# A change to a kernel

A Trainium2 kernel in raw Bass. Each change is traced through the code before it is run; then its result is given, and at the end why.

## The inputs

The reference program's inputs, by name, type and shape:

~~~text
x: float32 [8, 128, 128]
ctx_1024: float32 [8, 128, 128]
fside_BxSxS2_0: float32 [8, 128, 128]
mask_1x1xSxS2_ic1: int32 [1, 1, 128, 128]
mask_1x1xSxS2_ik0: int32 [1, 1, 128, 128]
L0_attn_gamma: float32 [128]
L0_attn_beta: float32 [128]
L0_attn_w_qkv: float32 [384, 128]
L0_xattn_Wk: float32 [128, 128]
L0_xattn_bk: float32 [128]
L0_xattn_Wv: float32 [128, 128]
L0_xattn_bv: float32 [128]
L0_xattn_Wo: float32 [128, 128]
L0_xattn_bo: float32 [128]
L0_xattn_gammas: float32 [16, 1, 1]
L0_ffn_w1: float32 [512, 128]
L0_ffn_b1: float32 [512]
L0_ffn_w2: float32 [128, 512]
L0_ffn_b2: float32 [128]
L1_attn_Wq: float32 [128, 1024]
L1_attn_Wk: float32 [128, 1024]
L1_attn_Wv: float32 [128, 1024]
L1_attn_W_pre_th: float32 [16, 16]
L1_attn_W_post_th: float32 [16, 16]
L1_attn_mem_k: float32 [16, 4, 64]
L1_attn_mem_v: float32 [16, 4, 64]
L1_attn_head_scale_params: float32 [1, 16, 1, 1]
L1_attn_Wg: float32 [128, 1024]
L1_attn_bg: float32 [1024]
L1_attn_Wo: float32 [1024, 128]
L1_xattn_Wq: float32 [128, 128]
L1_xattn_bq: float32 [128]
L1_xattn_Wk: float32 [128, 128]
L1_xattn_bk: float32 [128]
L1_xattn_Wv: float32 [128, 128]
L1_xattn_bv: float32 [128]
L1_xattn_Wo: float32 [128, 128]
L1_xattn_bo: float32 [128]
L1_ffn_attn_mask: bool [512, 512]
L1_ffn_Wg: float32 [128, 16]
L1_ffn_Wq: float32 [16, 128, 64]
L1_ffn_bq: float32 [16, 64]
L1_ffn_Wkv: float32 [16, 128, 128]
L1_ffn_bkv: float32 [16, 128]
L1_ffn_Wo: float32 [16, 64, 128]
L1_ffn_bo: float32 [128]
L1_ffn_ln_g: float32 [128]
L1_ffn_ln_b: float32 [128]
L2_attn_in_w: float32 [128, 512]
L2_attn_in_b: float32 [512]
L2_attn_conv_w: float32 [4, 1, 256]
L2_attn_conv_b: float32 [256]
L2_attn_A: float32 [256, 16]
L2_attn_Dp: float32 [256]
L2_attn_B_w: float32 [256, 16]
L2_attn_B_b: float32 [16]
L2_attn_C_w: float32 [256, 16]
L2_attn_C_b: float32 [16]
L2_attn_dt_w: float32 [256, 256]
L2_attn_dt_b: float32 [256]
L2_attn_out_w: float32 [256, 128]
L2_attn_out_b: float32 [128]
L2_xattn_w_q: float32 [128, 128]
L2_xattn_b_q: float32 [128]
L2_xattn_w_k: float32 [128, 128]
L2_xattn_b_k: float32 [128]
L2_xattn_w_v: float32 [128, 128]
L2_xattn_b_v: float32 [128]
L2_xattn_w_o: float32 [128, 128]
L2_xattn_b_o: float32 [128]
L2_ffn_w_gate: float32 [384, 128]
L2_ffn_w_up: float32 [384, 128]
L2_ffn_w_down: float32 [128, 384]
L3_attn_Wq: float32 [128, 128]
L3_attn_bq: float32 [128]
L3_attn_Wk: float32 [128, 128]
L3_attn_bk: float32 [128]
L3_attn_Wv: float32 [128, 128]
L3_attn_bv: float32 [128]
L3_attn_Wo: float32 [128, 128]
L3_attn_bo: float32 [128]
L3_xattn_Wq: float32 [128, 128]
L3_xattn_bq: float32 [128]
L3_xattn_Wk: float32 [128, 128]
L3_xattn_bk: float32 [128]
L3_xattn_Wv: float32 [128, 128]
L3_xattn_bv: float32 [128]
L3_xattn_Wo: float32 [128, 128]
L3_xattn_bo: float32 [128]
L3_xattn_prefix_k: float32 [16, 10, 8]
L3_xattn_prefix_v: float32 [16, 10, 8]
L3_ffn_Ws1: float32 [128, 64]
L3_ffn_Ws2: float32 [64, 128]
L3_ffn_W1: float32 [8, 128, 64]
L3_ffn_W2: float32 [8, 64, 128]
L3_ffn_Wr: float32 [128, 8]
~~~

## The kernel

This version passes the check below. Parts that the changes do not touch are left out, as marked.

~~~python
from contextlib import ExitStack
import numpy as np
import concourse.bass as bass
from concourse import mybir
F32, BF16, F16, F8, I32 = (mybir.dt.float32, mybir.dt.bfloat16, mybir.dt.float16,
                           mybir.dt.float8e4, mybir.dt.int32)
ALU = mybir.AluOpType
ACT = mybir.ActivationFunctionType
AX = mybir.AxisListType
LAYERS = 12
CLEAR_BEFORE = (2, 5, 8)
B, S, D = 8, 128, 128
H, DH = 16, 8
HH = 4
HALF = 8
# ... lines 16 to 28 left out
class Scope:
    sems = []
    def __init__(self, nc, name):
        self.nc, self.name, self.stack = nc, name, ExitStack()
# ... lines 33 to 36 left out
    def sb(self, name, shape, dt=F32):
        return self.stack.enter_context(self.nc.sbuf_tensor(f"{self.name}_{name}", shape, dt))
    def ps(self, name, shape, dt=F32):
        return self.stack.enter_context(self.nc.psum_tensor(f"{self.name}_{name}", shape, dt))
    def sem(self, name):
        sem = self.nc.alloc_semaphore(f"{self.name}_{name}")
        Scope.sems.append(sem)
        return sem
# ... lines 45 to 48 left out
def inverse_root(pool, cm, var, out, eps_set, out_set, count):
    n = out.shape[1]
    pool.tensor_tensor(out, var, cm.eps[:, 0:n], ALU.add).then_inc(eps_set, 1)
    pool.wait_ge(eps_set, count)
    pool.tensor_tensor(out, out, cm.minus_half[:, 0:n], ALU.pow).then_inc(out_set, 1)
# ... lines 54 to 57 left out
def bcast_last(ap, n):
    return ap.unsqueeze(2).broadcast_to([ap.shape[0], ap.shape[1], n])
# ... lines 60 to 82 left out
def offsets():
    at, spans, n = {}, {}, 0
    for seg, items in COLS.items():
        first = n
# ... lines 87 to 95 left out
class LayerNorm:
    def __init__(self, sc):
        self.r = sc.sb("ln_r", [128, D])
        self.stats = sc.sb("ln_stats", [128, 6])
        self.mv = sc.sb("ln_mv", [128, 2])
        self.rstd = sc.sb("ln_rstd", [128, 1])
        self.xn = sc.sb("ln_xn", [128, D])
        self.y_read = sc.sem("ln_y_read")
        self.step = sc.sem("ln_step")
        self.var_set = sc.sem("ln_var_set")
        self.eps_set = sc.sem("ln_eps_set")
        self.rstd_set = sc.sem("ln_rstd_set")
        self.xn_set = sc.sem("ln_xn_set")
        self.xT_mm = sc.sem("ln_xT_mm")
        self.xT_set = sc.sem("ln_xT_set")
        self.x_stored = sc.sem("ln_x_stored")
    def dve_stats(self, dve, nc, cm, y, b):
        after(dve, self.xn_set, b)
        nc.vector.tensor_tensor(self.r[:], y, cm.x[:, b, :], ALU.add).then_inc(self.y_read, 1)
        dve.wait_ge(self.y_read, b + 1)
        nc.vector.bn_stats(self.stats[:], self.r[:]).then_inc(self.step, 1)
        cm.stand_alone(dve)
        dve.wait_ge(self.step, b + 1)
        nc.vector.bn_aggr(self.mv[:], self.stats[:]).then_inc(self.var_set, 1)
    def dve_scale(self, dve, nc, cm, b):
        dve.wait_ge(self.rstd_set, b + 1)
        after(dve, self.xT_mm, b)
        after(dve, self.x_stored, b)
        nc.vector.tensor_scalar(self.xn[:], self.r[:], self.mv[:, 0:1], self.rstd[:], ALU.subtract,
                                ALU.mult).then_inc(self.xn_set, 1)
    def pe_transpose(self, nc, pe, cm, out, b):
        pe.wait_ge(self.xn_set, b + 1)
        after(pe, self.xT_set, b)
        nc.tensor.transpose(out, self.xn[:], cm.ident).then_inc(self.xT_mm, 1)
    def act_copy(self, act, nc, cm, out, b):
        act.wait_ge(self.xT_mm, b + 1)
        nc.scalar.activation(cm.xT[:, b, :], out, ACT.Copy).then_inc(self.xT_set, 1)
    def pool_store(self, pool, cm, b):
        pool.wait_ge(self.var_set, b + 1)
# ... lines 135 to 140 stand in the diff
        r = sc.sb("r", [128, B, D])
        stats, mv, rstd = sc.sb("stats", [128, B, 6]), sc.sb("mv", [128, B, 2]), sc.sb("rstd", [128, B])
        r_set, stats_set, mv_set, eps_set, rstd_set, xn_set, xT_mm, xT_set = (
            sc.sem(n) for n in ("r_set", "stats_set", "mv_set", "eps_set", "rstd_set", "xn_set", "xT_mm", "xT_set"))
        halves = [slice(0, PART), slice(PART, B)]
        with nc.Block() as block:
            @block.vector
            def _(dve):
                for n, half in enumerate(halves):
                    nc.vector.tensor_tensor(r[:, half, :], y[:, half, :], cm.x[:, half, :], ALU.add).then_inc(r_set, 1)
                    dve.wait_ge(r_set, n + 1)
                    for b in range(half.start, half.stop):
                        nc.vector.bn_stats(stats[:, b, :], r[:, b, :]).then_inc(stats_set, 1)
                    for b in range(half.start, half.stop):
                        dve.wait_ge(stats_set, b + 1)
                        nc.vector.bn_aggr(mv[:, b, :], stats[:, b, :]).then_inc(mv_set, 1)
                for n, half in enumerate(halves):
                    dve.wait_ge(rstd_set, n + 1)
                    for b in range(half.start, half.stop):
                        nc.vector.tensor_scalar(cm.x[:, b, :], r[:, b, :], mv[:, b, 0:1], rstd[:, b:b + 1],
                                                ALU.subtract, ALU.mult).then_inc(xn_set, 1)
            @block.gpsimd
            def _(pool):
                for n, half in enumerate(halves):
                    pool.wait_ge(mv_set, PART * (n + 1))
                    inverse_root(pool, cm, mv[:, half, 1], rstd[:, half], eps_set, rstd_set, n + 1)
            @block.tensor
            def _(pe):
                for b in range(B):
                    pe.wait_ge(xn_set, b + 1)
                    nc.tensor.transpose(nT_ps[:, b, :], cm.x[:, b, :], cm.ident).then_inc(xT_mm, 1)
            @block.scalar
            def _(act):
                for n, half in enumerate(halves):
                    act.wait_ge(xT_mm, PART * (n + 1))
                    nc.scalar.activation(cm.xT[:, half, :], nT_ps[:, half, :], ACT.Copy).then_inc(xT_set, 1)
def attention(nc, cm, name, kv="x", bias=False, mask=None, project=True, rope=False, prefix=False, src="x"):
    xT = cm.xnT if src == "xn" else cm.xT
    kvT = cm.ctxT if kv == "ctx" else xT
    scale = DH ** -0.5
    steps = 5 if prefix else 4
    w = lambda n: cm.col(f"{name}_{n}")
    with Scope(nc, name) as sc:
# ... lines 184 to 188 left out
        v_ps, y_ps, oT_ps, nT_ps = (row_bank[:, n * D:(n + 1) * D] for n in range(4))
# ... lines 190 to 228 left out
        with nc.Block() as block:
            @block.gpsimd
            def _(pool):
                for n in range(2):
                    pool.memset(v[n][:], 0.0).then_inc(zero_set, 1)
                for n in range(2):
                    pool.wait_ge(zero_set, n + 1)
                    pool.memset(v[n][:, :, DH:DH + 1], 1.0).then_inc(consts_set, 1)
                if project:
                    cm.need(pool, name)
                    pool.tensor_tensor(cm.x[:], cm.x[:], bcast_mid(w("bo"), B), ALU.add).then_inc(skip_set, 1)
                for b in range(B):
                    ln.pool_store(pool, cm, b)
            @block.tensor
            def _(pe):
# ... lines 244 to 256 left out
                def score(b):
                    pe.wait_ge(qk_set, b + 1)
                    after(pe, diff_set, 2 * b)
                    bank = lambda g: scores[:, g // 2, HH * (g % 2):HH * (g % 2) + HH, :]
# ... lines 261 to 515 left out
def distance_attention(nc, cm, name, kv="x", bias=False, mask=None, project=True, rope=False,
              prefix=False, distance=False, src="x"):
    xT = cm.xnT if src == "xn" else cm.xT
    kvT = cm.ctxT if kv == "ctx" else xT
    scale = DH ** -0.5
# ... lines 521 to 526 left out
        v_ps, y_ps = bankC[:, 0:D], bankC[:, D:2 * D]
        oT_ps, nT_ps = bankD[:, 0:D], bankD[:, D:2 * D]
# ... lines 529 to 571 left out
        oT_mm, oT_set, y_mm = sc.sem("oT_mm"), sc.sem("oT_set"), sc.sem("y_mm")
# ... lines 573 to 1012 left out
def quantized_ffn(nc, cm):
# ... lines 1014 to 1016 left out
    with Scope(nc, name) as sc:
        h_ps = [sc.ps(f"h_ps{n}", [128, 512]) for n in range(3)]
        y_ps, nT_ps, b2_ps = sc.ps("y_ps", [128, B, D]), sc.ps("nT_ps", [128, B, S]), sc.ps("b2_ps", [128, 512])
# ... lines 1020 to 1025 left out
        h_mm, h_set, y_mm, y_set = sc.sem("h_mm"), sc.sem("h_set"), sc.sem("y_mm"), sc.sem("y_set")
        with nc.Block() as block:
            @block.vector
            def _(dve):
# ... lines 1030 to 1042 left out
                for half in range(2):
                    part = slice(4 * half, 4 * half + 4)
# ... lines 1045 to 1068 left out
def expert_ffn(nc, cm):
    name = "l3f"
    UNITS = [(half, c) for half in range(2) for c in range(CH3 + 1)]
    with Scope(nc, name) as sc:
        h_ps = [sc.ps(f"h_ps{n}", [128, 512]) for n in range(2)]
        share_ps = [sc.ps(f"share_ps{n}", [128, 512]) for n in range(2)]
        y_ps, nT_ps = sc.ps("y_ps", [128, B, D]), sc.ps("nT_ps", [128, B, S])
# ... lines 1076 to 1087 left out
        with nc.Block() as block:
            @block.tensor
            def _(pe):
# ... lines 1091 to 1102 left out
                def spread(u):
                    half, c = UNITS[u]
                    n = routed(u)
                    if c < CH3:
                        if n >= 2:
                            pe.wait_ge(weighted, n - 1)
                        nc.tensor.matmul(share_ps[n % 2][:], sel[:, 2 * c:2 * c + 2, :].rearrange("p e f -> p (e f)"),
                                         shareT[:, half * 512:half * 512 + 512], start=True,
                                         stop=True).then_inc(spread_mm, 1)
# ... lines 1112 to 1134 left out
            def _(act):
                act.wait_ge(v, LESS_READY)
                nc.scalar.activation(ex[:], ex[:], ACT.Exp).then_inc(exp_set, 1)
                for u, (half, c) in enumerate(UNITS):
                    act.wait_ge(h_mm, u + 1)
                    out = h[rows(c), c, half * 512:half * 512 + 512]
                    nc.scalar.activation(out, h_ps[u % 2][rows(c), :], ACT.Relu).then_inc(relu_set, 1)
                    act.wait_ge(relu_set, u + 1)
                    nc.scalar.activation(out, out, ACT.Square).then_inc(h_set, 1)
            @block.vector
            def _(dve):
                done = [0]
                def step(ins):
                    done[0] += 1
                    ins.then_inc(v, 1)
                    dve.wait_ge(v, done[0])
# ... lines 1151 to 1158 left out
                step(nc.vector.tensor_tensor(ex[:, :, 0:EXPERTS], logit[:], bcast_last(top[:, :, 0], EXPERTS),
                                             ALU.subtract))
                step(nc.vector.tensor_tensor(ex[:, :, EXPERTS], top[:, :, 1], top[:, :, 0], ALU.subtract))
                assert done[0] == LESS_READY
                step(nc.vector.tensor_tensor(high[:], logit[:], bcast_last(top[:, :, 1], EXPERTS), ALU.is_ge))
                dve.wait_ge(exp_set, 1)
                step(nc.vector.tensor_scalar(den[:], ex[:, :, EXPERTS], 1.0, None, ALU.add))
                step(nc.vector.reciprocal(den[:], den[:]))
                step(nc.vector.tensor_tensor(whole[:], ex[:, :, 0:EXPERTS], bcast_last(den[:], EXPERTS), ALU.mult))
# ... lines 1168 to 1171 left out
                step(nc.vector.tensor_copy(shareT[:], nT_ps[0:EXPERTS, :, :].rearrange("p b t -> p (b t)")))
                for u, (half, c) in enumerate(UNITS):
# ... lines 1174 to 1178 left out
                        nc.vector.tensor_tensor(out, out, share_ps[n % 2][:], ALU.mult).then_inc(weighted, 1)
        residual_norm(nc, cm, f"{name}_ln", y_ps, nT_ps)
LESS_READY = 2 + B + 2
SHARES_READY = LESS_READY + 6
CH2 = 3
BLOCK, BLOCKS = 32, 3 * CH2 * 4
ROUND = 1.5 * 2.0 ** 23
# ... lines 1186 to 1303 stand in the diff
    name = "l2a"
    with Scope(nc, name) as sc:
        b_ps, c_ps = sc.ps("b_ps", [128, B * S]), sc.ps("c_ps", [128, B * S])
        acc_ps = [sc.ps(f"acc_ps{c}", [128, B * S]) for c in range(CH)]
        xz = sc.sb("xz", [128, CH, B, S + TAPS - 1])
        gate, conv, act_in = (sc.sb(n, [128, CH, B, S]) for n in ("gate", "conv", "act_in"))
# ... lines 1310 to 1320 left out
        zeroed, mm = sc.sem("zeroed"), sc.sem("mm")
# ... lines 1322 to 1325 left out
        flat = lambda z: z[:].rearrange("p c b t -> p (c b t)")
# ... lines 1327 to 1329 left out
        halves = (slice(0, SPAN), slice(SPAN, 2 * SPAN))
        bx_ps = lambda n: b_ps[:, halves[n % 2]]
        with nc.Block() as block:
            @block.gpsimd
            def _(pool):
                pool.memset(xz[:], 0.0).then_inc(zeroed, 1)
                pool.memset(decay[:], 0.0).then_inc(zeroed, 1)
            @block.tensor
            def _(pe):
                cm.need(pe, name)
                xs = cm.xT[:].rearrange("p b t -> p (b t)")
                for m in range(4):
                    for half in range(2):
                        cols = slice(half * 512, half * 512 + 512)
# ... lines 1344 to 1348 left out
                for m in range(CH):
                    for half in range(2):
                        cols = slice(half * 512, half * 512 + 512)
# ... lines 1352 to 1356 left out
                for half in range(2):
                    cols = slice(half * 512, half * 512 + 512)
# ... lines 1359 to 1405 left out
                for b in range(B):
                    y_ps = b_ps[:, b * D:(b + 1) * D]
# ... lines 1408 to 1413 left out
            def _(act):
# ... lines 1415 to 1442 left out
                def scale_ident(s):
                    after(act, bx_mm, 2 * CH * (s - 1))
                    for b in range(B):
                        last = nc.scalar.activation(diag[:, s % 2, b, :], cm.ident, ACT.Identity,
                                                    scale=bT[:, b, s:s + 1])
                    last.then_inc(diag_set, 1)
                def decays(s, c):
                    k = CH * s + c
                    after(act, hs_set, 2 * (k - 1))
                    nc.scalar.activation(decay[:, k % 2, :, 1:S], dt[:, c, :, 1:S], ACT.Exp,
                                         scale=cm.col("l2a_A")[:, c * ST + s:c * ST + s + 1]).then_inc(decay_set, 1)
# ... lines 1454 to 1470 left out
                def step(ins):
                    done[0] += 1
                    ins.then_inc(v, 1)
                    dve.wait_ge(v, done[0])
# ... lines 1475 to 1547 left out
        gb_ps, nT_ps = sc.ps("gb_ps", [128, 512]), sc.ps("nT_ps", [128, B, S])
        gb = sc.sb("gb", [128, 2, D])
        y = sc.sb("y", [128, B, D])
        stats, mv, rstd = sc.sb("stats", [128, B, 6]), sc.sb("mv", [128, B, 2]), sc.sb("rstd", [128, B])
        gb_mm, gb_set, stats_set, mv_set, eps_set, rstd_set, y_set = (
            sc.sem(n) for n in ("gb_mm", "gb_set", "stats_set", "mv_set", "eps_set", "rstd_set", "y_set"))
        with nc.Block() as block:
            @block.gpsimd
            def _(pool):
                cm.need(pool, "const")
                pool.wait_ge(mv_set, B)
                inverse_root(pool, cm, mv[:, :, 1], rstd[:], eps_set, rstd_set, 1)
            @block.tensor
            def _(pe):
                nc.tensor.matmul(gb_ps[:, 0:2 * D], cm.ones_row, cm.row("l1f_ln"), start=True,
                                 stop=True).then_inc(gb_mm, 1)
# ... lines 1564 to 1587 left out
TCH = H * E1 // 128
ROWS_K = 16
# ... lines 1590 to 1601 left out
def mixed_scores(nc, cm, scores_dram, v_all):
    with Scope(nc, "l1p") as sc:
# ... lines 1604 to 1609 left out
        norm = sc.sb("norm", [128, 2, H])
# ... lines 1611 to 1621 left out
        pair = lambda t, c: t[:, 2 * c:2 * c + 2, :].rearrange("p h e -> p (h e)")
        FILLS = ((0, 3), (3, 3), (6, 2))
        with nc.Block() as block:
            @block.sync
            def _(sp):
                for t, name, sem in ((wq, "l1a_wq", wq_in), (wk, "l1a_wk", wk_in), (wv, "l1a_wv", wv_in)):
                    sp.dma_start(t[:], cm.A[name]).then_inc(sem, 16)
                with sp.Fori(0, B) as b:
                    sp.wait_ge(dots_act, 3 * b + 3)
                    sp.wait_ge(dots_dve, 3 * b + 3)
                    sp.dma_start(scores_dram[b].rearrange("g i j -> i g j"), dots[:]).then_inc(stored, 16)
                sp.wait_ge(stored, 16 * B)
            @block.gpsimd
            def _(pool):
                cm.need(pool, "const")
                pool.wait_ge(mem_dve, 2)
                pool.tensor_tensor(mem_norm[:], mem_norm[:], cm.minus_half[0:32, 0:2], ALU.pow).then_inc(mem_inv, 1)
# ... lines 1639 to 1645 left out
            def _(pe):
                cm.need(pe, "l1a")
                def project(out, w, b):
                    for half in range(2):
                        cols = slice(half * 512, half * 512 + 512)
                        last = nc.tensor.matmul(out[:, cols], cm.xT[:, b, :], w[:, cols], start=True, stop=True)
                    return last
                for b in range(-1, B):
# ... lines 1654 to 1684 left out
                    for f, (c0, n) in enumerate(FILLS):
# ... lines 1686 to 1688 left out
                        for c in range(c0, c0 + n):
                            for odd in range(2):
                                part = slice(64 * odd, 64 * odd + 64)
# ... lines 1692 to 1720 left out
            def _(dve):
# ... lines 1722 to 1725 left out
                nc.vector.tensor_reduce(mem_norm[:], mem[:], AX.X, ALU.add).then_inc(clip_mem, 1)
# ... lines 1727 to 1729 left out
                nc.vector.tensor_tensor(mem[:], mk, bcast_last(mem_norm[:], E1), ALU.mult).then_inc(mem_dve, 2)
# ... lines 1731 to 1739 left out
                def iteration(b, nxt, cur):
# ... lines 1741 to 1744 left out
                    if nxt:
                        for n in range(2):
                            dve.wait_ge(sq_set, 2 * b + 3 + n)
                            after(dve, normed, 2 * b + 2)
                            nc.vector.tensor_reduce(norm[:, n, :], heads(squares[:, n, :]), AX.X,
                                                    ALU.add).then_inc(sum_set, 1)
                        dve.wait_ge(sum_set, 2 * b + 4)
                        nc.vector.tensor_scalar(norm[:], norm[:], 1e-24, None, ALU.max).then_inc(clip_set, 1)
# ... lines 1753 to 1755 left out
                    if nxt:
                        dve.wait_ge(length_set, b + 2)
                        nc.vector.reciprocal(norm[:], norm[:]).then_inc(inv_set, 1)
                        dve.wait_ge(inv_set, b + 2)
                        nc.vector.tensor_tensor(qn[:], heads(q_ps[:]), bcast_last(norm[:, 0, :], E1),
# ... lines 1761 to 1763 left out
                    if nxt:
                        nc.vector.tensor_tensor(kn[:], heads(k_ps[:]), bcast_last(norm[:, 1, :], E1),
                                                ALU.mult).then_inc(normed, 1)
                    if cur:
                        copy_dots(b, 2)
                steps(dve, iteration)
def block_width(k):
    return ROWS_K * (k + 1) + MEM
# ... lines 1772 to 1777 stand in the diff
        at_ps = [sc.ps(f"at_ps{n}", [128, 4, 128]) for n in range(2)]
        mem_ps = sc.ps("mem_ps", [128, 512])
        pre, post = sc.sb("pre", [128, 128]), sc.sb("post", [128, 128])
        score, weight = sc.sb("score", [128, 2, ROWS_K * J]), sc.sb("weight", [128, 2, ROWS_K * J])
        minus = sc.sb("minus", [128, ROWS_K * J])
# ... lines 1783 to 1788 stand in the diff
        (pad_set, mats_set, mix_mm, mix_set, causal_set, max_set, neg_set, exp_set, minus_set, kth,
         taken, bound_set, kept, recip_set, weights_set, at_mm, at_set, mem_mm, mem_set, mem_stored) = (sc.sem(n) for n in names)
        loaded_rows = [sc.sem(f"loaded_rows{k}") for k in range(BLOCKS_K)]
        def block_of(buf, k):
            w = block_width(k)
            return buf[:, 0:ROWS_K * w].rearrange("p (i j) -> p i j", i=ROWS_K)
# ... lines 1795 to 1797 left out
        with nc.Block() as block:
            @block.sync
            def _(sp):
                for k in ORDER_K:
                    r = slice(ROWS_K * k, ROWS_K * (k + 1))
                    sp.dma_start(rows[:, r, :], scores_dram.rearrange("b g i j -> (b g) i j")[:, r, :]) \
                        .then_inc(loaded_rows[k], 16)
                sp.wait_ge(mem_set, BLOCKS_K)
                sp.dma_start(mem_dram, mem_w[:]).then_inc(mem_stored, 16)
                sp.wait_ge(mem_stored, 16)
            @block.gpsimd
            def _(pool):
                for n, k in enumerate(ORDER_K):
# ... lines 1811 to 1815 left out
                    part = block_of(score[:, n % 2, :], k)[:, :, w - ROWS_K:]
                    pool.affine_select(out=part, in_=part, compare_op=ALU.is_ge, fill=LOWEST, base=0,
# ... lines 1818 to 1857 left out
            def _(act):
                def copy_mixed(n):
# ... lines 1860 to 1863 left out
                    for f in range(fills[n]):
                        u = filled[n] + f
                        act.wait_ge(mix_mm, u + 1)
                        nc.scalar.activation(score[:, n % 2, f * m * w:(f + 1) * m * w], mix_ps[u % 4][:, 0:m * w],
                                             ACT.Copy).then_inc(mix_set, 1)
# ... lines 1869 to 1877 left out
                def copy_again(n):
                    k = ORDER_K[n]
                    act.wait_ge(mem_mm, n + 1)
                    nc.scalar.activation(mem_w[:, :, ROWS_K * k:ROWS_K * (k + 1)],
                                         mem_ps[:, 0:MEM * ROWS_K].rearrange("p (m i) -> p m i", m=MEM),
                                         ACT.Copy).then_inc(mem_set, 1)
                    for f in range(ROWS_K // 4):
# ... lines 1885 to 1887 left out
                        nc.scalar.activation(rows[:, i:i + 4, 0:128], at_ps[u % 2][:], ACT.Copy).then_inc(at_set, 1)
# ... lines 1889 to 1894 left out
                    if n:
                        copy_again(n - 1)
            @block.vector
            def _(dve):
                cm.need(dve, "l1a")
                nc.vector.scalar_tensor_tensor(out=pre[:], in0=cm.col("l1a_pre"), scalar=QK_SCALE,
# ... lines 1901 to 1906 stand in the diff
                    k = ORDER_K[n]
                    dve.wait_ge(causal_set, n + 1)
                    if n >= 2:
                        dve.wait_ge(exp_set, n - 1)
                    nc.vector.tensor_reduce(neg_max[:, n % 2, :], block_of(score[:, n % 2, :], k), AX.X,
                                            ALU.max).then_inc(max_set, 1)
# ... lines 1913 to 1916 left out
                for n, k in enumerate(ORDER_K):
# ... lines 1918 to 1971 left out
def mixed_output(nc, cm, mem_dram, rows, v_all):
    with Scope(nc, "l1o") as sc:
        o_ps = [sc.ps(f"o_ps{n}", [128, 1024]) for n in range(2)]
        g_ps = sc.ps("g_ps", [128, 1024])
        y_ps, nT_ps = sc.ps("y_ps", [128, 512]), sc.ps("nT_ps", [128, 512])
# ... lines 1977 to 1980 left out
        gate, og = sc.sb("gate", [128, TCH, S]), sc.sb("og", [128, TCH, S])
        names = ("w_in", "mem_in", "wo_set", "g_mm", "g_add", "g_set", "o_mm", "og_set", "y_mm")
        (w_in, mem_in, wo_set, g_mm, g_add, g_set, o_mm, og_set, y_mm) = (sc.sem(n) for n in names)
        flat = lambda z: z[:].rearrange("p c t -> p (c t)")
# ... lines 1985 to 1987 left out
            def _(sp):
                for t, name in ((wg, "l1a_wg"), (wo, "l1a_wo"), (mem_v, "l1a_mv")):
                    sp.dma_start(t[:], cm.A[name]).then_inc(w_in, 16)
                sp.dma_start(mem_w[:], mem_dram.rearrange("(b h) m i -> (h m) b i", b=B)).then_inc(mem_in, 16)
            @block.gpsimd
            def _(pool):
                with pool.Fori(0, B) as b:
                    ln.pool_store(pool, cm, b)
# ... lines 1996 to 2039 left out
            def _(act):
                for b in range(B):
                    act.wait_ge(g_add, b + 1)
                    nc.scalar.activation(flat(gate), flat(gate), ACT.Sigmoid).then_inc(g_set, 1)
                    if b >= 2:
                        ln.act_copy(act, nc, cm, nT_ps[:, 0:D], b - 2)
                for p in (B - 2, B - 1):
                    ln.act_copy(act, nc, cm, nT_ps[:, 0:D], p)
# ... lines 2048 to 2073 left out
        stats, mv = sc.sb("stats", [128, B, 6]), sc.sb("mv", [128, B, 2])
        rstd, xh = sc.sb("rstd", [128, B]), sc.sb("xh", [128, B, D])
        xhT = sc.ps("xhT", [128, B // 2, 512])
        stats_set, mv_set, eps_set, rstd_set = (sc.sem(n) for n in ("stats_set", "mv_set", "eps_set", "rstd_set"))
# ... lines 2078 to 2080 left out
            def _(sp):
                load(sp)
# ... lines 2083 to 2096 left out
            def _(pool):
                cm.need(pool, "const")
                pool.wait_ge(mv_set, B)
                inverse_root(pool, cm, mv[:, :, 1], rstd[:], eps_set, rstd_set, 1)
            @block.tensor
            def _(pe):
                cm.need(pe, "const")
                for b in range(B):
                    pe.wait_ge(xh_set, b + 1)
                    nc.tensor.transpose(xhT[:, b // 2, b % 2 * S:(b % 2 + 1) * S], xh[:, b, :],
                                        cm.ident).then_inc(xhT_mm, 1)
            @block.scalar
            def _(act):
                cm.need(act, "l0a")
                for b in range(0, B, 2):
                    act.wait_ge(xhT_mm, b + 2)
                    nc.scalar.activation(cm.xnT[:, b:b + 2, :], xhT[:, b // 2, 0:2 * S], ACT.Identity,
                                         scale=cm.col("l0a_gamma"), bias=cm.col("l0a_beta")).then_inc(xnT_set, 1)
def program(nc, A, out):
    at, spans, n_cols, rows, n_rows = offsets()
    with ExitStack() as ctx:
        sb = lambda name, shape, dt=F32: ctx.enter_context(nc.sbuf_tensor(name, shape, dt))
        sem = lambda name: ctx.enter_context(nc.semaphore(name))
        cm = Common()
        cm.A = A
        pack, row_pack = sb("pack", [128, n_cols]), sb("row_pack", [1, n_rows])
        cm.x, cm.xT, ctxT = (sb(n, [128, B, S]) for n in ("x_tok", "xT", "ctxT"))
# ... lines 2124 to 2127 left out
        cm.ctxT, cm.pdiff, cm.ident_bf = ctxT, pdiff[:], ident_bf
        cm.col = lambda name: pack[:, at[name][0]:at[name][0] + at[name][1]]
        cm.row = lambda name: row_pack[:, rows[name][0]:rows[name][0] + rows[name][1]]
        cm.ident, cm.minus_half, cm.eps = cm.col("ident"), cm.col("minus_half"), cm.col("eps")
        cm.gammas = cm.col("gammas")
        cm.ones_row = cm.row("ones")
        cm.masks = {"causal": mask_f[:, 0, :], "ic1": mask_f[:, 1, :], "ik0": mask_f[:, 2, :]}
        cm.x_loaded, out_stored, masks_set = sem("x_loaded"), sem("out_stored"), sem("masks_set")
        masks_loaded, rows_loaded = sem("masks_loaded"), sem("rows_loaded")
        ctx_loaded, pdiff_loaded = sem("ctx_loaded"), sem("pdiff_loaded")
        cm.ctx_loaded, cm.pdiff_loaded = ctx_loaded, pdiff_loaded
        loaded = {seg: sem(f"loaded_{seg}") for seg in spans}
        def need(eng, seg):
            eng.wait_ge(loaded[seg], 16)
        def stand_alone(eng):
            eng.wait_ge(cm.x_loaded, 16)
        cm.need, cm.stand_alone = need, stand_alone
# ... lines 2145 to 2199 left out
            def _(sp):
                sp.dma_start(out.rearrange("b t d -> t b d"), cm.x[:]).then_inc(out_stored, 16)
                sp.wait_ge(out_stored, 16)
# ... lines 2203 to 2245 left out
    for half in range(2):
# ... lines 2247 to 2312 left out
~~~

## The check

Each version is built for the chip and then run in the instruction-level simulator with its race detector on. The run must end, and the outputs must be finite and agree with the reference within bounds. A version can fail by a data race, a semaphore race, a deadlock, NaN or inf, wrong values, a read of memory that it has not written, or a refusal by the build. The simulator fills memory that was never written with NaN and refuses most reads of bytes that still belong to an earlier tile.

## Change 1, to the kernel above

~~~diff
--- before.py
+++ after.py
@@ -135,6 +135,47 @@
         inverse_root(pool, cm, self.mv[:, 1:2], self.rstd[:], self.eps_set, self.rstd_set, b + 1)
         pool.wait_ge(self.xn_set, b + 1)
         pool.tensor_copy(cm.x[:, b, :], self.xn[:]).then_inc(self.x_stored, 1)
+class GroupNorm:
+    SIZE = 2
+    def __init__(self, sc):
+        self.r = sc.sb("gn_r", [128, B, D])
+        self.stats, self.mv = sc.sb("gn_stats", [128, B, 6]), sc.sb("gn_mv", [128, B, 2])
+        self.rstd = sc.sb("gn_rstd", [128, B])
+        self.r_set, self.stats_set, self.mv_set, self.eps_set, self.rstd_set, self.xn_set, self.xT_mm, self.xT_set = (
+            sc.sem(f"gn_{n}") for n in ("r_set", "stats_set", "mv_set", "eps_set", "rstd_set", "xn_set", "xT_mm",
+                                        "xT_set"))
+    def span(self, g):
+        return slice(g * self.SIZE, (g + 1) * self.SIZE)
+    def dve_stats(self, nc, dve, cm, y, g):
+        part = self.span(g)
+        nc.vector.tensor_tensor(self.r[:, part, :], y[:, part, :], cm.x[:, part, :], ALU.add).then_inc(self.r_set, 1)
+        dve.wait_ge(self.r_set, g + 1)
+        for b in range(part.start, part.stop):
+            nc.vector.bn_stats(self.stats[:, b, :], self.r[:, b, :]).then_inc(self.stats_set, 1)
+        for b in range(part.start, part.stop):
+            dve.wait_ge(self.stats_set, b + 1)
+            nc.vector.bn_aggr(self.mv[:, b, :], self.stats[:, b, :]).then_inc(self.mv_set, 1)
+    def pool_root(self, pool, cm, g):
+        part = self.span(g)
+        pool.wait_ge(self.mv_set, part.stop)
+        inverse_root(pool, cm, self.mv[:, part, 1], self.rstd[:, part], self.eps_set, self.rstd_set, g + 1)
+    def dve_scale(self, nc, dve, cm, g):
+        part = self.span(g)
+        dve.wait_ge(self.rstd_set, g + 1)
+        for b in range(part.start, part.stop):
+            nc.vector.tensor_scalar(cm.x[:, b, :], self.r[:, b, :], self.mv[:, b, 0:1], self.rstd[:, b:b + 1],
+                                    ALU.subtract, ALU.mult).then_inc(self.xn_set, 1)
+    def pe_transpose(self, nc, pe, cm, nT, g):
+        part = self.span(g)
+        for b in range(part.start, part.stop):
+            pe.wait_ge(self.xn_set, b + 1)
+            mm = nc.tensor.transpose(nT[:, b, :], cm.x[:, b, :], cm.ident)
+        mm.then_inc(self.xT_mm, 1)
+    def act_copy(self, nc, act, cm, nT, g):
+        part = self.span(g)
+        act.wait_ge(self.xT_mm, g + 1)
+        nc.scalar.activation(cm.xT[:, part, :], nT[:, part, :], ACT.Copy).then_inc(self.xT_set, 1)
+GROUPS = B // GroupNorm.SIZE
 def residual_norm(nc, cm, name, y, nT_ps):
     PART = B // 2
     with Scope(nc, name) as sc:
@@ -1186,118 +1227,199 @@
 N = B * S
 def gated_ffn(nc, cm):
     name = "l2f"
+    HALF = N // 2
     with Scope(nc, name) as sc:
         proj_ps = sc.ps("proj_ps", [128, 2 * CH2, 512])
-        small_ps = sc.ps("small_ps", [128, 512])
+        max_ps = sc.ps("max_ps", [128, 512])
         y_ps, nT_ps = (proj_ps[:, n:n + 2, :].rearrange("p n (b d) -> p (n b) d", d=D) for n in (0, 2))
-        w, wr = sc.sb("w", [128, BLOCKS, BLOCK]), sc.sb("wr", [128, BLOCKS, BLOCK])
-        wmax, ws, wi = sc.sb("wmax", [128, BLOCKS]), sc.sb("ws", [128, BLOCKS]), sc.sb("wi", [128, BLOCKS])
         wT = sc.sb("wT", [128, 3 * CH2, 128])
         xq = sc.sb("xq", [128, N])
         up, gate, sig = (sc.sb(n, [128, CH2, N]) for n in ("up", "gate", "sig"))
-        cmax, gmax = sc.sb("cmax", [128, 1]), sc.sb("gmax", [1, 1])
-        pair, pairs = sc.sb("pair", [1, 2]), sc.sb("pairs", [128, 2])
-        v, a, t = sc.sem("v"), sc.sem("a"), sc.sem("t")
-        wT_mm, wT_set, proj_mm, proj_set = (sc.sem(n) for n in ("wT_mm", "wT_set", "proj_mm", "proj_set"))
-        w_flat = w[:].rearrange("p n k -> p (n k)")
+        part_max = sc.sb("part_max", [128, 5, 2 * CH2])
+        col_max, all_max = sc.sb("col_max", [128, 5]), sc.sb("all_max", [128, 5])
+        scale, inv = sc.sb("scale", [128, 5]), sc.sb("inv", [128, 5])
+        gate_step, last_inv = sc.sb("gate_step", [128, 1]), sc.sb("last_inv", [128, 1])
+        norm = GroupNorm(sc)
+        v, col_set, all_mm = sc.sem("v"), sc.sem("col_set"), sc.sem("all_mm")
+        wT_mm, wT_set, xq_set = sc.sem("wT_mm"), sc.sem("wT_set"), sc.sem("xq_set")
+        gate_mm, up_mm, gate_copied, up_copied = (sc.sem(n) for n in ("gate_mm", "up_mm", "gate_copied", "up_copied"))
+        gate_read, up_read = sc.sem("gate_read"), sc.sem("up_read")
+        gate_q, sig_set, inv_set, up_q = (sc.sem(n) for n in ("gate_q", "sig_set", "inv_set", "up_q"))
+        up_round = sc.sem("up_round")
+        last_q, y_mm = sc.sem("last_q"), sc.sem("y_mm")
+        X, GATE, UP, PROD, LAST = range(5)
+        cols = lambda h: slice(h * HALF, (h + 1) * HALF)
+        group = lambda g: slice(g * GroupNorm.SIZE * S, (g + 1) * GroupNorm.SIZE * S)
+        w_flat = cm.col("l2f_w")
         with nc.Block() as block:
             @block.vector
             def _(dve):
-                cm.need(dve, name)
                 done = [0]
                 def step(ins):
                     done[0] += 1
                     ins.then_inc(v, 1)
+                def settle():
                     dve.wait_ge(v, done[0])
-                def quantize(flat, n):
-                    step(nc.vector.tensor_reduce(cmax[:], flat, AX.X, ALU.max, apply_absolute_value=True))
-                    dve.wait_ge(t, 2 * n + 1)
-                    step(nc.vector.tensor_reduce(gmax[:], small_ps[0:1, 0:128], AX.X, ALU.max))
-                    step(nc.vector.tensor_scalar(pair[:, 0:1], gmax[:], 1.0 / 32767.0, 1e-12, ALU.mult, ALU.max))
-                    step(nc.vector.reciprocal(pair[:, 1:2], pair[:, 0:1]))
-                    dve.wait_ge(t, 2 * n + 2)
-                    step(nc.vector.tensor_copy(pairs[:], small_ps[:, 128:130]))
-                    step(nc.vector.tensor_scalar(flat, flat, pairs[:, 1:2], ROUND, ALU.mult, ALU.add))
-                    step(nc.vector.tensor_scalar(flat, flat, -ROUND, -32768.0, ALU.add, ALU.max))
-                    step(nc.vector.tensor_scalar(flat, flat, 32767.0, pairs[:, 0:1], ALU.min, ALU.mult))
-                step(nc.vector.tensor_reduce(wmax[:], cm.col("l2f_w").rearrange("p (n k) -> p n k", k=BLOCK),
-                                             AX.X, ALU.max, apply_absolute_value=True))
-                step(nc.vector.tensor_scalar(ws[:], wmax[:], 1.0 / 7.0, 1e-12, ALU.mult, ALU.max))
-                step(nc.vector.reciprocal(wi[:], ws[:]))
-                step(nc.vector.tensor_tensor(wr[:], cm.col("l2f_w").rearrange("p (n k) -> p n k", k=BLOCK),
-                                             bcast_last(wi[:], BLOCK), ALU.mult))
-                step(nc.vector.tensor_scalar(wr[:], wr[:], ROUND, -ROUND, ALU.add, ALU.add))
-                step(nc.vector.tensor_scalar(wr[:], wr[:], -8.0, 7.0, ALU.max, ALU.min))
-                nc.vector.tensor_tensor(w[:], wr[:], bcast_last(ws[:], BLOCK), ALU.mult).then_inc(wT_set, 1)
+                def fold(n, k):
+                    settle()
+                    nc.vector.tensor_reduce(col_max[:, n:n + 1], part_max[:, n, 0:k], AX.X, ALU.max).then_inc(col_set, 1)
+                def scales(n, order):
+                    dve.wait_ge(all_mm, order)
+                    step(nc.vector.tensor_reduce(all_max[:, n:n + 1], max_ps[:, 0:128], AX.X, ALU.max))
+                    settle()
+                    step(nc.vector.tensor_scalar(scale[:, n:n + 1], all_max[:, n:n + 1],
+                                                 gate_step[:] if n == LAST else 1.0 / 32767.0, 1e-12, ALU.mult, ALU.max))
+                    settle()
+                    nc.vector.reciprocal(inv[:, n:n + 1], scale[:, n:n + 1]).then_inc(inv_set, 1)
+                    dve.wait_ge(inv_set, order)
                 xs = cm.xT[:].rearrange("p b t -> p (b t)")
-                step(nc.vector.tensor_copy(xq[:], xs))
-                quantize(xq[:], 0)
-                for half in range(2):
-                    dve.wait_ge(proj_mm, half + 1)
-                    nc.vector.tensor_copy(up[:, :, half * 512:half * 512 + 512],
-                                          proj_ps[:, 0:CH2, :]).then_inc(proj_set, 1)
-                dve.wait_ge(proj_set, 4)
-                flat = lambda z: z[:].rearrange("p c t -> p (c t)")
-                quantize(flat(gate), 1)
-                dve.wait_ge(a, 1)
-                step(nc.vector.tensor_scalar(flat(sig), flat(sig), 65536.0, ROUND, ALU.mult, ALU.add))
-                step(nc.vector.tensor_scalar(flat(sig), flat(sig), -ROUND, 0.0, ALU.add, ALU.max))
-                step(nc.vector.tensor_scalar(flat(sig), flat(sig), 65535.0, 1.0 / 65536.0, ALU.min, ALU.mult))
-                step(nc.vector.tensor_tensor(flat(gate), flat(gate), flat(sig), ALU.mult))
-                quantize(flat(gate), 2)
-                quantize(flat(up), 3)
-                step(nc.vector.tensor_tensor(flat(gate), flat(gate), flat(up), ALU.mult))
-                quantize(flat(gate), 4)
+                nc.vector.tensor_reduce(col_max[:, X:X + 1], xs, AX.X, ALU.max,
+                                        apply_absolute_value=True).then_inc(col_set, 1)
+                scales(X, 1)
+                for h in range(2):
+                    step(nc.vector.tensor_scalar(xq[:, cols(h)], xs[:, cols(h)], inv[:, X:X + 1], ROUND, ALU.mult, ALU.add))
+                    settle()
+                    nc.vector.tensor_scalar(xq[:, cols(h)], xq[:, cols(h)], -ROUND, scale[:, X:X + 1], ALU.add,
+                                            ALU.mult).then_inc(xq_set, 1)
+                for h in range(2):
+                    dve.wait_ge(gate_mm, h + 1)
+                    for k in range(CH2 * h, CH2 * h + CH2):
+                        nc.vector.tensor_reduce(part_max[:, GATE, k:k + 1], proj_ps[:, k, :], AX.X, ALU.max,
+                                                apply_absolute_value=True).then_inc(gate_read, 1)
+                dve.wait_ge(gate_read, 2 * CH2)
+                fold(GATE, 2 * CH2)
+                scales(GATE, 2)
+                for c in range(CH2):
+                    dve.wait_ge(gate_copied, CH2 + c + 1)
+                    step(nc.vector.tensor_scalar(gate[:, c, :], gate[:, c, :], inv[:, GATE:GATE + 1], ROUND, ALU.mult, ALU.add))
+                    settle()
+                    nc.vector.tensor_scalar(gate[:, c, :], gate[:, c, :], -ROUND, scale[:, GATE:GATE + 1], ALU.add,
+                                            ALU.mult).then_inc(gate_q, 1)
+                for h in range(2):
+                    dve.wait_ge(up_mm, h + 1)
+                    for k in range(CH2 * h, CH2 * h + CH2):
+                        nc.vector.tensor_reduce(part_max[:, UP, k:k + 1], proj_ps[:, k, :], AX.X, ALU.max,
+                                                apply_absolute_value=True).then_inc(up_read, 1)
+                dve.wait_ge(up_read, 2 * CH2)
+                fold(UP, 2 * CH2)
+                for c in range(CH2):
+                    dve.wait_ge(sig_set, c + 1)
+                    step(nc.vector.tensor_scalar(sig[:, c, :], sig[:, c, :], 65536.0, ROUND, ALU.mult, ALU.add))
+                    if c == 0:
+                        scales(UP, 3)
+                    settle()
+                    step(nc.vector.tensor_scalar(sig[:, c, :], sig[:, c, :], ROUND + 65535.0, -ROUND, ALU.min, ALU.add))
+                    settle()
+                    dve.wait_ge(gate_q, c + 1)
+                    step(nc.vector.scalar_tensor_tensor(out=gate[:, c, :], in0=sig[:, c, :], scalar=1.0 / 65536.0,
+                                                        in1=gate[:, c, :], op0=ALU.mult, op1=ALU.mult))
+                    settle()
+                    step(nc.vector.tensor_reduce(part_max[:, PROD, c:c + 1], gate[:, c, :], AX.X, ALU.max,
+                                                 apply_absolute_value=True))
+                fold(PROD, CH2)
+                scales(PROD, 4)
+                for c in range(CH2):
+                    step(nc.vector.tensor_scalar(gate[:, c, :], gate[:, c, :], inv[:, PROD:PROD + 1], ROUND, ALU.mult, ALU.add))
+                    if c == 0:
+                        step(nc.vector.tensor_scalar(gate_step[:], scale[:, PROD:PROD + 1], 1.0 / 32767.0, None, ALU.mult))
+                    dve.wait_ge(up_q, c + 1)
+                    settle()
+                    step(nc.vector.scalar_tensor_tensor(out=gate[:, c, :], in0=gate[:, c, :], scalar=-ROUND,
+                                                        in1=up[:, c, :], op0=ALU.add, op1=ALU.mult))
+                    settle()
+                    step(nc.vector.tensor_reduce(part_max[:, LAST, c:c + 1], gate[:, c, :], AX.X, ALU.max,
+                                                 apply_absolute_value=True))
+                fold(LAST, CH2)
+                scales(LAST, 5)
+                step(nc.vector.tensor_tensor(last_inv[:], inv[:, LAST:LAST + 1], scale[:, PROD:PROD + 1], ALU.mult))
+                settle()
+                for g in range(GROUPS):
+                    step(nc.vector.tensor_scalar(gate[:, :, group(g)], gate[:, :, group(g)], last_inv[:], ROUND, ALU.mult,
+                                                 ALU.add))
+                    settle()
+                    nc.vector.tensor_scalar(gate[:, :, group(g)], gate[:, :, group(g)], -ROUND, scale[:, LAST:LAST + 1],
+                                            ALU.add, ALU.mult).then_inc(last_q, 1)
+                for g in range(GROUPS):
+                    dve.wait_ge(y_mm, g + 1)
+                    norm.dve_stats(nc, dve, cm, y_ps, g)
+                    if g:
+                        norm.dve_scale(nc, dve, cm, g - 1)
+                norm.dve_scale(nc, dve, cm, GROUPS - 1)
             @block.scalar
             def _(act):
                 for c in range(3):
                     act.wait_ge(wT_mm, c + 1)
                     nc.scalar.activation(wT[:, CH2 * c:CH2 * c + CH2, :], proj_ps[:, c, 0:CH2 * 128],
                                          ACT.Copy).then_inc(wT_set, 1)
-                for half in range(2):
-                    act.wait_ge(proj_mm, half + 1)
-                    nc.scalar.activation(gate[:, :, half * 512:half * 512 + 512],
-                                         proj_ps[:, CH2:2 * CH2, :], ACT.Copy).then_inc(proj_set, 1)
-                act.wait_ge(v, GATE_QUANTIZED)
-                nc.scalar.activation(sig[:], gate[:], ACT.Sigmoid).then_inc(a, 1)
+                for h in range(2):
+                    for c in range(CH2):
+                        act.wait_ge(gate_read, CH2 * h + c + 1)
+                        nc.scalar.activation(gate[:, c, cols(h)], proj_ps[:, CH2 * h + c, :],
+                                             ACT.Copy).then_inc(gate_copied, 1)
+                for h in range(2):
+                    for c in range(CH2):
+                        act.wait_ge(up_read, CH2 * h + c + 1)
+                        nc.scalar.activation(up[:, c, cols(h)], proj_ps[:, CH2 * h + c, :],
+                                             ACT.Copy).then_inc(up_copied, 1)
+                for c in range(CH2):
+                    act.wait_ge(gate_q, c + 1)
+                    nc.scalar.activation(sig[:, c, :], gate[:, c, :], ACT.Sigmoid).then_inc(sig_set, 1)
+                for g in range(GROUPS):
+                    norm.act_copy(nc, act, cm, nT_ps, g)
+            @block.gpsimd
+            def _(pool):
+                pool.wait_ge(inv_set, 3)
+                pool.wait_ge(up_copied, 2 * CH2)
+                for c in range(CH2):
+                    pool.tensor_scalar(up[:, c, :], up[:, c, :], inv[:, UP:UP + 1], ROUND, ALU.mult,
+                                       ALU.add).then_inc(up_round, 1)
+                    pool.wait_ge(up_round, c + 1)
+                    pool.tensor_scalar(up[:, c, :], up[:, c, :], -ROUND, scale[:, UP:UP + 1], ALU.add,
+                                       ALU.mult).then_inc(up_q, 1)
+                for g in range(GROUPS):
+                    norm.pool_root(pool, cm, g)
             @block.tensor
             def _(pe):
-                cm.need(pe, "const")
-                def spread(n, first):
-                    pe.wait_ge(v, first)
-                    nc.tensor.transpose(small_ps[0:1, 0:128], cmax[:], cm.ident).then_inc(t, 1)
-                    pe.wait_ge(v, first + 3)
-                    nc.tensor.matmul(small_ps[:, 128:130], cm.ones_row, pair[:], start=True, stop=True).then_inc(t, 1)
-                pe.wait_ge(wT_set, 1)
+                def spread(n, order):
+                    pe.wait_ge(col_set, order)
+                    nc.tensor.matmul(max_ps[:, 0:128], col_max[:, n:n + 1].broadcast_to([128, 128]), cm.ident,
+                                     start=True, stop=True).then_inc(all_mm, 1)
                 for c in range(3):
                     for k in range(CH2):
                         mm = nc.tensor.transpose(proj_ps[:, c, k * 128:(k + 1) * 128],
                                                  w_flat[:, (CH2 * c + k) * 128:(CH2 * c + k + 1) * 128], cm.ident)
                     mm.then_inc(wT_mm, 1)
-                spread(0, W_STEPS + 2)
-                pe.wait_ge(v, W_STEPS + 1 + Q_STEPS)
-                pe.wait_ge(wT_set, 4)
-                for half in range(2):
-                    if half:
-                        pe.wait_ge(proj_set, 2)
-                    for c in range(2 * CH2):
-                        mm = nc.tensor.matmul(proj_ps[:, c, :], wT[:, c, :], xq[:, half * 512:half * 512 + 512],
+                    if c == 0:
+                        spread(X, 1)
+                pe.wait_ge(wT_set, 3)
+                for h in range(2):
+                    pe.wait_ge(xq_set, h + 1)
+                    for c in range(CH2):
+                        mm = nc.tensor.matmul(proj_ps[:, CH2 * h + c, :], wT[:, CH2 + c, :], xq[:, cols(h)],
                                               start=True, stop=True)
-                    mm.then_inc(proj_mm, 1)
-                first = W_STEPS + 1 + Q_STEPS
-                for n, between in ((1, 0), (2, 4), (3, 0), (4, 1)):
-                    first += between
-                    spread(n, first + 1)
-                    first += Q_STEPS
-                pe.wait_ge(v, first)
-                for b in range(B):
+                    mm.then_inc(gate_mm, 1)
+                spread(GATE, 2)
+                for h in range(2):
+                    pe.wait_ge(gate_copied, CH2 * h + CH2)
                     for c in range(CH2):
-                        nc.tensor.matmul(y_ps[:, b, :], gate[:, c, b * S:(b + 1) * S], wT[:, 2 * CH2 + c, :],
-                                         start=c == 0, stop=c == CH2 - 1)
-        residual_norm(nc, cm, f"{name}_ln", y_ps, nT_ps)
-W_STEPS = 6
-Q_STEPS = 8
-GATE_QUANTIZED = W_STEPS + 1 + 2 * Q_STEPS
+                        mm = nc.tensor.matmul(proj_ps[:, CH2 * h + c, :], wT[:, c, :], xq[:, cols(h)],
+                                              start=True, stop=True)
+                    mm.then_inc(up_mm, 1)
+                spread(UP, 3)
+                spread(PROD, 4)
+                spread(LAST, 5)
+                pe.wait_ge(up_copied, 2 * CH2)
+                for g in range(GROUPS):
+                    pe.wait_ge(last_q, g + 1)
+                    for b in range(g * GroupNorm.SIZE, (g + 1) * GroupNorm.SIZE):
+                        for c in range(CH2):
+                            mm = nc.tensor.matmul(y_ps[:, b, :], gate[:, c, b * S:(b + 1) * S], wT[:, 2 * CH2 + c, :],
+                                                  start=c == 0, stop=c == CH2 - 1)
+                    mm.then_inc(y_mm, 1)
+                    if g > 1:
+                        norm.pe_transpose(nc, pe, cm, nT_ps, g - 2)
+                for g in range(GROUPS - 2, GROUPS):
+                    norm.pe_transpose(nc, pe, cm, nT_ps, g)
 DI, CH, ST = 256, 2, 16
 TAPS = 4
 def state_space(nc, cm):
@@ -1772,6 +1894,27 @@
 def mix_rows(k):
     n = 512 // block_width(k)
     return max(m for m in (1, 2, 4, 8, 16) if m <= n)
+class GatedWeights:
+    def __init__(self, sc):
+        self.wmax, self.ws, self.wi = sc.sb("gw_max", [128, BLOCKS]), sc.sb("gw_s", [128, BLOCKS]), sc.sb("gw_i", [128, BLOCKS])
+        self.step = sc.sem("gw_step")
+    def dve_quantize(self, nc, dve, cm):
+        cm.need(dve, "l2f")
+        w = cm.col("l2f_w").rearrange("p (n k) -> p n k", k=BLOCK)
+        nc.vector.tensor_reduce(self.wmax[:], w, AX.X, ALU.max, apply_absolute_value=True).then_inc(self.step, 1)
+        dve.wait_ge(self.step, 1)
+        nc.vector.tensor_scalar(self.ws[:], self.wmax[:], 1.0 / 7.0, 1e-12, ALU.mult, ALU.max).then_inc(self.step, 1)
+        dve.wait_ge(self.step, 2)
+        nc.vector.reciprocal(self.wi[:], self.ws[:]).then_inc(self.step, 1)
+        dve.wait_ge(self.step, 3)
+        nc.vector.tensor_tensor(w, w, bcast_last(self.wi[:], BLOCK), ALU.mult).then_inc(self.step, 1)
+        dve.wait_ge(self.step, 4)
+        nc.vector.tensor_scalar(w, w, ROUND, -ROUND, ALU.add, ALU.add).then_inc(self.step, 1)
+        dve.wait_ge(self.step, 5)
+        nc.vector.tensor_scalar(w, w, -8.0, 7.0, ALU.max, ALU.min).then_inc(self.step, 1)
+        dve.wait_ge(self.step, 6)
+        nc.vector.tensor_tensor(w, w, bcast_last(self.ws[:], BLOCK), ALU.mult).then_inc(self.step, 1)
+        dve.wait_ge(self.step, 7)
 def mixed_weights(nc, cm, scores_dram, mem_dram, rows):
     with Scope(nc, "l1w") as sc:
         mix_ps = [sc.ps(f"mix_ps{n}", [128, 512]) for n in range(4)]
@@ -1783,6 +1926,7 @@
         low = sc.sb("low", [128, ROWS_K, 8])
         neg_max, total = sc.sb("neg_max", [128, 2, ROWS_K]), sc.sb("total", [128, 2, ROWS_K])
         mem_w = sc.sb("mem_w", [128, MEM, S])
+        gated = GatedWeights(sc)
         names = ("pad_set", "mats_set", "mix_mm", "mix_set", "causal_set", "max_set", "neg_set",
                  "exp_set", "minus_set", "kth", "taken", "bound_set", "kept", "recip_set", "weights_set", "at_mm", "at_set", "mem_mm",
                  "mem_set", "mem_stored")
@@ -1901,6 +2045,7 @@
                                                in1=cm.col("same_batch"), op0=ALU.mult, op1=ALU.mult).then_inc(mats_set, 1)
                 nc.vector.tensor_tensor(post[:], cm.col("l1a_post"), cm.col("same_batch"), ALU.mult) \
                     .then_inc(mats_set, 2)
+                gated.dve_quantize(nc, dve, cm)
                 n_kth = n_kept = n_taken = n_minus = n_bound = 0
                 round_found, round_taken = {}, {}
                 def maximum(n):
~~~

### Trace

1. Hunks in order.
 - `GroupNorm` is new. It has SBUF `r`, `stats`, `mv`, `rstd` and eight semaphores, and handles two batches per group, so GROUPS = 4.
 - `gated_ffn` is rewritten. `proj_ps` has 6 banks and `max_ps` 1. `y_ps` is banks 0-1 of `proj_ps` and `nT_ps` banks 2-3. `residual_norm` is no longer called here. Scale columns X, GATE, UP, PROD, LAST replace `pair`/`pairs`. Pool quantizes `up`.
 - `GatedWeights` is new: in-place quantization of `l2f_w` on the Vector queue, with `gw_step`.
 - `mixed_weights` constructs it and calls `dve_quantize` after `post`.

2. Weights. Does every step of `dve_quantize` see the one before? `gw_step` runs 1..7 with a wait after each increment. The last is `dve.wait_ge(self.step, 7)`. The data is 36 × 32 = 1152 columns, which equals the nine 128-column transposes in `gated_ffn`. The load is covered by `cm.need(dve, "l2f")`. PE reads `w_flat` in a later block. Where the load is issued, the layer order and the block-end join are in left-out lines.

3. Space. The three new arrays in `mixed_weights` are 36 × 4 = 144 bytes each, 432 in all. `gated_ffn` drops `w` and `wr`, 9216 bytes, and `gn_r` replaces the 4096-byte `r` of `residual_norm`. PSUM is 6 + 1 = 7 banks of 8. `gated_ffn` now takes 27 semaphores where it and its norm took 15; the budget is in left-out lines.

4. Scale chain. `col_set` is incremented by the X reduce and then by `fold` for GATE, UP, PROD and LAST, giving 1..5. `spread` waits 1..5 in the same order. `all_mm` and `inv_set` go 1..5 likewise. Can `spread(GATE, 2)` overwrite `max_ps` while the X maximum is read? The X reduce is a `step`, and `settle()` follows it before `col_set` can reach 2. The chain is ordered. The product with `cm.ident` gives out[m, n] = col_max[n] on every partition, so the reduce yields the global maximum.

5. PSUM reuse among projections. Gate h=0 writes banks 0-2 after `pe.wait_ge(wT_set, 3)`, and h=1 writes banks 3-5. Vector reads bank k and increments `gate_read`. Scalar copies bank k after `gate_read` ≥ k+1. Up h=0 waits `gate_copied` ≥ 3 and h=1 waits 6. The same bank is thus never shared by the reader pair, nor rewritten early. `pe.wait_ge(up_copied, 2 * CH2)` guards the reuse of banks 0-3 as `y_ps` and `nT_ps`.

6. Gate and sigmoid. `gate[:, c, :]` needs both halves: `wait_ge(gate_copied, CH2 + c + 1)` is 4, 5, 6, the h=1 copies. Sigmoid c waits `gate_q` ≥ c+1. Vector rewrites `gate[:, c, :]` only after `sig_set` ≥ c+1. For c=0, `scales(UP, 3)` sits between a step and its `settle()`; the count still covers both.

7. Pool. `inv_set` ≥ 3 gives the UP scale, because `scale` was settled before the reciprocal. `up_copied` ≥ 6 gives the data. Between the two passes there is `pool.wait_ge(up_round, c + 1)`, and Vector waits `up_q` ≥ c+1. All operands are in SBUF, as Pool requires.

8. Arithmetic. For LAST, `gate` holds (PROD integer) × up, without the PROD scale. `gate_step` = scale[PROD]/32767 makes scale[LAST] the true scale, and `last_inv` = inv[LAST] × scale[PROD] restores the factor. The clips dropped after a multiply by `inv` never bind: |x·inv| is at most about 32767. The sigmoid's upper clip stays as `ROUND + 65535.0`. Values agree.

9. Deadlock in the tail. All four `last_q` increments precede Vector's first `y_mm` wait. At g=2 PE issues y group 2, then transposes group 0, waiting `xn_set` 1 and 2. Vector reaches that after stats 0, stats 1 and scale 0, needing `y_mm` only up to 2 plus Pool's root 0. At g=3 the transposes of group 1 need stats 2, hence `y_mm` 3, already issued. No cycle.

10. Banks in the tail. `y_ps[:, b, :]` is 128 fp32 = 512 bytes, so batches 0-3 fill bank 0 and 4-7 bank 1. Group 0 (b 0, 1) and group 1 (b 2, 3) share bank 0; groups 2 and 3 share bank 1. Does anything keep Vector's read of one group apart from PE's write of the next?
 - Vector: `dve.wait_ge(y_mm, g + 1)` and then a read of `y[:, part, :]`.
 - PE for the next group: only `pe.wait_ge(last_q, g + 1)`, then the matmuls.
 - g=0: Vector may read bank 0 once `y_mm` = 1. PE writes b 2, 3 of bank 0 once `last_q` = 2. Neither waits for the other. Vector has two more groups to quantize first, so overlap depends on speed.
 - g=2: PE waits `xn_set` 1 and 2 for its two transposes, then writes b 6, 7 in bank 1. After scale 0, which raises `xn_set` to 2, Vector goes straight to stats 2, reading b 4, 5 in bank 1, with `y_mm` = 3 already met. The two start from the same event and nothing orders them.

11. `nT_ps` has the same shape. Scalar's `act_copy` of group 0 reads bank 2 after `xT_mm` ≥ 1. PE's transposes of b 2, 3 into bank 2 wait only `xn_set` 3 and 4. `xT_set` is incremented and waited on by nothing in the printed code. Groups 2 and 3 repeat this in bank 3.

12. Do disjoint columns excuse it? The Trainium skill's PSUM page says two engines on one bank and 32-partition quadrant at once collide even at disjoint columns, and that guarding must go by bank, not address. All operands here span 128 partitions, so every quadrant is shared. In `residual_norm` the copies went by halves of four batches, one whole bank each; groups of two cut each bank in half.

13. Remaining Vector accesses. `dve_scale` writes `cm.x` of group g-1 after `r_set` covered its read. `mv` is ordered through `mv_set`, Pool and `rstd_set`. These hold.

14. Weighing. Scales, projections, quantization, values and liveness close. What stays open is PE writing a bank that Vector (`y_ps`) or Scalar (`nT_ps`) reads, with no semaphore between them. The earliest pair is y group 1 against the read of group 0; the tightest is y group 3 against the read of group 2. The forecast is a data race as a PSUM bank conflict. It passes only if no actual overlap occurs and the detector looks at bytes alone.

Verdict before the run: it fails with a data race (chance of passing: 36 in 100).

### Result

The version failed with a data race.

~~~text
PsumBankConflict: PSUM bank conflict (core 0): DVE READ(l2f_proj_ps) and the earlier PE WRITE(l2f_proj_ps) both use PSUM bank 0, partitions 0-31, and nothing orders them: the earlier instruction is PE instruction #2882 and engine DVE is only synchronized with PE instructions through #2876.
Prior Instruction I-9806 :  PE Matmult out=[dt.float32@l2f_proj_ps_set+384:[[3072, 128], [1, 128]]] in=[dt.float32@l2f_wT_set+1024:[[1152, 128], [1, 128]], dt.float32@l2f_gate_set+2432:[[3072, 128], [1, 128]]] start_tensor_calc=False stop_tensor_calc=True tile_size=(128, 128) tile_position=(0, 0)  update:S[l2f_y_mm]++1
Current Instruction I-9632 : DVE TensorTensor wait:S[l2f_y_mm]>=1 out=[dt.float32@l2f_gn_r_set:[[1024, 128], [1, 256]]] in=[dt.float32@l2f_proj_ps_set:[[3072, 128], [1, 256]], dt.float32@x_tok_set:[[1024, 128], [1, 256]]] op=AluOpType.add  update:S[l2f_gn_r_set]++1
~~~

## Trying a fix

Step 10 found this: PE #2882 is batch 3's last `y_ps` matmul (`l2f_proj_ps` +384), which raises `l2f_y_mm` for group 1; DVE's group 0 read knows PE only through #2876, six matmuls earlier. Odd groups need a reader wait. Step 11's `nT_ps` twin needs `xT_set` likewise.

~~~diff
--- before.py
+++ after.py
@@ -167,4 +167,6 @@
                                     ALU.subtract, ALU.mult).then_inc(self.xn_set, 1)
     def pe_transpose(self, nc, pe, cm, nT, g):
+        if g % 2:
+            pe.wait_ge(self.xT_set, g)
         part = self.span(g)
         for b in range(part.start, part.stop):
@@ -1412,4 +1414,6 @@
                 for g in range(GROUPS):
                     pe.wait_ge(last_q, g + 1)
+                    if g % 2:
+                        pe.wait_ge(norm.r_set, g)
                     for b in range(g * GroupNorm.SIZE, (g + 1) * GroupNorm.SIZE):
                         for c in range(CH2):
~~~

Each odd group now enters its shared bank only after `r_set` or `xT_set` shows the preceding group was read; even groups enter another bank. Liveness holds: `r_set` 3 needs `y_mm` 3 and scale 0, and the transposes of group 0 precede y group 3; `xT_set` 3 needs only the transposes of group 2. No semaphore or space is added. Wrong values hidden by the early stop remain the main risk. Chance of passing: 90 in 100.

The patched version passed the check.

The run confirms that both odd-group waits pass the check and that values and liveness close; neither wait was tested alone, and the patched version was not run on a chip. The patch cures the fault and keeps groups of two. It gives up the overlap of an odd group's PE writes with the preceding group's read. The forecast's "`xT_set` 3 needs only the transposes of group 2" is too narrow: Scalar's copies 0 and 1, and their transposes, come first.

## Why change 1 failed

The deciding rule is in both the message and the Trainium skill's PSUM page: two engines in one bank and quadrant must be ordered, whatever the columns. In the earlier kernel all y matmuls ended before `residual_norm`'s block read them, and its copies took four batches, one whole bank.

A chip would be harmed if the accesses coincide: the page gives `PSUM_COLLISION` and wrong data. Whether they do coincide on a chip was not tried.

The trace in hindsight. Step 10 decided it, with step 12 supplying the bank rule; step 14's "earliest pair" is the one reported.

Step 6's "only after `sig_set` ≥ c+1" is too wide: it holds for the product, while the two quantizing writes of `gate[:, c, :]` come before the sigmoid, the first after a wait for `gate_copied`. Step 10's "already met" is not established: y group 2 waits for `last_q` 3, and scale 0 does not require `y_mm` 3. Vector waits for it itself.

The result settles the detector doubt in step 14: disjoint columns and a merely earlier write were still refused. Step 11's `nT_ps` pair was not reported; the patched version orders it too. Steps 2 and 3 left points on left-out lines.

To carry over. When a whole-block hand-over is split into smaller groups, check that each group keeps to its own PSUM banks or 32-partition quadrants, or that a wait orders the next group's writes after the previous group's reads; disjoint columns of one bank do not separate two engines.
